# A change to a kernel

A Trainium2 kernel in raw Bass. Each change is traced through the code before it is run; then its result is given, and at the end why.

## The inputs

From the reference program:

~~~python
kernel_name = 'mk_xattn_ffn_d2_seqx_r8_6875d8'
~~~

The reference program's inputs, by name, type and shape:

~~~text
x: float32 [4, 256, 256]
ctx_2048: float32 [4, 256, 256]
L0_xattn_w: float32 [256]
L0_xattn_u: float32 [256]
L0_ffn_kernel: float32 [256, 256]
L0_ffn_bias: float32 [256]
L1_xattn_ln_w: float32 [256]
L1_xattn_ln_b: float32 [256]
L1_xattn_wq: float32 [2048, 256]
L1_xattn_wq_scale: float32 []
L1_xattn_q_in_scale: float32 [256]
L1_xattn_wqx: float32 [2048, 256]
L1_xattn_wqx_scale: float32 []
L1_xattn_qx_in_scale: float32 [256]
L1_xattn_wk: float32 [1024, 256]
L1_xattn_wk_scale: float32 []
L1_xattn_k_in_scale: float32 [256]
L1_xattn_wv: float32 [1024, 256]
L1_xattn_wv_scale: float32 []
L1_xattn_v_in_scale: float32 [256]
L1_xattn_w_kv_x: float32 [2048, 256]
L1_xattn_qln_w: float32 [128]
L1_xattn_qln_b: float32 [128]
L1_xattn_kln_w: float32 [128]
L1_xattn_kln_b: float32 [128]
L1_xattn_qxln_w: float32 [128]
L1_xattn_qxln_b: float32 [128]
L1_xattn_kxln_w: float32 [128]
L1_xattn_kxln_b: float32 [128]
L1_xattn_wproj: float32 [256, 4096]
L1_xattn_proj_w_scale: float32 []
L1_xattn_proj_in_scale: float32 []
L1_xattn_proj_smooth: float32 [4096]
L1_ffn_conv_w: float32 [256, 2]
L1_ffn_Wq: float32 [256, 128]
L1_ffn_Wk: float32 [256, 128]
L1_ffn_Wv: float32 [256, 256]
L1_ffn_Wg: float32 [256, 256]
L1_ffn_router_w: float32 [16, 16, 2]
L1_ffn_Wout: float32 [256, 256]
~~~

## The kernel

This version passes the check below. Parts that the changes do not touch are left out, as marked.

~~~python
from contextlib import ExitStack
import math
import numpy as np
import concourse.bass as bass
from concourse import mybir
ALU = mybir.AluOpType
ACT = mybir.ActivationFunctionType
F32 = mybir.dt.float32
F32R = mybir.dt.float32r
BF16 = mybir.dt.bfloat16
U16 = mybir.dt.uint16
AX_X = mybir.AxisListType.X
RMAX = bass.bass_isa.ReduceOp.max
P = 128
EPS = 1e-5
ROUND = 1.5 * 2.0 ** 23
QMAX = 127.0
FP8_MAX = 448.0
FP8_TINY = 2.0 ** -6
FP8_SHIFT = 1.5 * 2.0 ** 4
EXP_BITS = 0x7F80
NEG_INF = -1e38
class Chain:
    def __init__(self, engine, semaphore):
        self.engine, self.semaphore, self.count = engine, semaphore, 0
    def add(self, instruction):
        self.count += 1
        instruction.then_inc(self.semaphore, 1)
        return self.count
    def wait(self, count=None):
        self.engine.wait_ge(self.semaphore, self.count if count is None else count)
def build_program(nc, a, out):
    B, S, D = a["x"].shape
    NT, KT = S // P, D // P
    HEADS = a["L1_xattn_wq"].shape[0] // P
    G = a["L1_xattn_wk"].shape[0] // P
    HPG = HEADS // G
    UNITS = B * G
    CAT = a["L1_xattn_wproj"].shape[1]
    assert (NT, KT, HPG) == (2, 2, 2) and S == D == 256 and CAT == 2 * HEADS * P
    SCALE = 1.0 / math.sqrt(P)
# ... lines 42 to 45 left out
    with main:
        def sem(name):
            return main.enter_context(nc.semaphore(name))
        def sb(name, shape, dt=F32, stack=main):
            return stack.enter_context(nc.sbuf_tensor(name, shape, dt))
# ... lines 51 to 70 left out
        NROWS = sum(k for _, k in rows)
# ... lines 72 to 78 left out
        def vc(name, c=0, n=1):
            o = place[name][0] + c
            return vec[:, o:o + n]
        IN_SCALES = [f"L1_xattn_{n}_in_scale" for n in ("q", "qx", "k", "v")]
        early = ExitStack()
        def eb(name, shape, dt=F32):
            return sb(name, shape, dt, early)
        WQ = [eb(f"WQ{i}", [P, 2, KT, 6 * P], F32R) for i in range(2)]
        WC = eb("WC", [P, KT, G, 2 * P])
# ... lines 88 to 99 left out
        WP = eb("WP", [P, CAT // P, D], BF16)
# ... lines 101 to 106 left out
        QT = [eb(f"QT{i}", [P, 2, HPG * S]) for i in range(2)]
# ... lines 108 to 110 left out
        V = [eb(f"V{i}", [P, 2, NT, P + 4]) for i in range(2)]
# ... lines 112 to 119 left out
        early.close()
        late = ExitStack()
        def lb(name, shape, dt=F32):
            return sb(name, shape, dt, late)
        W3 = lb("W3", [P, KT, 3 * D + H3])
        WK3 = lb("WK3", [P, B - 1, KT, D // 2])
# ... lines 126 to 148 left out
        bsq = lb("bsq", [P, T8, D])
        oT = lb("oT", [P, KT, B, S])
        late.close()
        smooth_dram = nc.dram_tensor("smooth_inverse", (CAT,), F32, kind="Internal").ap()
        wq_dram = nc.dram_tensor("wq_split", (G, P, 2 * KT * 6 * P), F32, kind="Internal").ap()
        bank = [main.enter_context(nc.psum_tensor(f"bank{i}", [P, 512], F32)) for i in range(8)]
        QB, SB, OB, XB = bank[0:4], bank[4:6], bank[6], bank[7]
        XBb = XB[:].bitcast(BF16)
        def slot(i):
            return tmp[:, i].rearrange("p (c n) -> p c n", c=KT)
        OX, PX, QX = slot(0), slot(1), slot(2)
        Kk, A2, E2, No, Aw, Ew = (slot(i)[:, :, 0:S] for i in range(3, 9))
        Y = No
        hb, craw = Ew, E2
        kern, kscaled = (Pt[:, 0, i].rearrange("p (k f) -> p k f", k=KT) for i in range(2))
        kdiag = Qn[:, 0, 0:2 * KT, :]
        X2 = XB[:].rearrange("p (a n) -> p a n", a=2)
        w16 = [w[:].rearrange("p j d -> p (j d)").bitcast(BF16).rearrange("p (j d e) -> p j d e", j=8, e=2)[:, :, :, 1] for w in wst]
        y4f, e4f = (tmp[:, i:i + 2].rearrange("p a n -> p (a n)").bitcast(BF16)[:, 0:4 * KT * S] for i in (3, 5))
        y4 = y4f.rearrange("p (j c n) -> p j c n", j=4, c=KT)
        lnT = PX[:, :, 1:S + 1]
        xqb, xqT = (tmp[:, i].bitcast(BF16)[:, 0:NT * D].rearrange("p (a n) -> p a n", a=2) for i in (3, 4))
        TURN_BANK = (QB[2], QB[3], QB[0])
        GUARD_BANK = (QB[2], QB[3])
        HEAD_BANK = ((QB[1], QB[2], QB[3], SB[1]), (SB[0], OB, SB[1], QB[0]), (SB[0], OB, SB[1], QB[0]), (SB[0], OB, SB[1], XB))
        OUT_W = 4
        ROUNDS = (
            ((4, 0), (4, 1), (4, 2)), ((4, 3), (5, 0), (5, 1)), ((5, 2), (5, 3), (6, 0)), ((6, 1), (6, 2), (6, 3)),
            ((7, 0), (7, 1), (7, 2)), ((7, 3), (0, OUT_W), (1, OUT_W)), ((2, OUT_W), (3, OUT_W), (4, OUT_W)),
            ((5, OUT_W), (6, OUT_W), (7, OUT_W)))
        def round_of(u, i):
            return (ROUNDS[u][i],) if u < G else ()
        def halves_of(g):
            return WQ[g] if g < 2 else stage
        def out_weights(g):
            return (w16[g // 2 % 2][:, 4 * (g % 2):4 * (g % 2) + 4, :]).rearrange("p (x o) f -> p x o f", x=2)
        def weigh_bank(u, t):
            return QB[3] if u == UNITS - 1 and t else OB
        def head(t, h):
            return QB[2 * t][:, h * P:(h + 1) * P] if h < 4 else QB[2 * t + 1][:, (h - 4) * 2 * P:(h - 4) * 2 * P + P]
        T3B = (QB[1], QB[0], QB[1], SB[1])
        P3A, P3B, OT3B, OUT3B = (QB[0], QB[2]), (QB[3], QB[1]), (SB[1], SB[0], QB[1], QB[3]), (OB, XB, QB[0], QB[2])
        LAST_OUT = SB
        fin = h3
        V0, G0, R0, K0 = D // 2, D // 2 + D, D // 2 + 2 * D, D // 2 + 2 * D + H3
        def rows3(buffer, l):
            return buffer[:, l * NT:(l + 1) * NT]
        def heads(buffer, l):
            return rows3(buffer, l).rearrange("p t (h d) -> p (t h) d", d=DV3)
        names = (
            "x_loaded x_rest_loaded ctx_loaded rows_loaded vecs_loaded kern_loaded bias_loaded smooth_loaded wst0_loaded "
            "wst1_loaded wp0_loaded wp1_loaded ism0_loaded ism1_loaded w3_loaded rw_loaded smooth_stored wq_stored wq01_stored "
            "wq0_loaded wq1_loaded out_stored "
            "consts_ready rowsT_done vec_ready inv_ready insw_ready smooth_inverted kernT_done kscale_ready kdiag_ready "
            "kspread_done skb_ready kq_ready "
            "wT_done cT3_done pT_done w_evac wc_evac wl_ready wp_evac "
            "ln_var ln_rstd h_ready h1_ready z_ready "
            "kT_done k_evac cT_done v_evac wkv_o_ready no_ready ew_ready diff_ready exp_ready ev_ready p_ready ap_ready "
            "den_ready y_ready yT_done x1_ready "
            "xq_ready xqT_done xqT_evac ffn_done ffn_read zT_done lnT_evac y4_ready xq4_ready "
            "qkv_done v_ready ss_ready rs_ready norm_done tr_done qt_evac hi_ready kxh_ready qxh_ready smax_done "
            "max_ready diag_ready st_done exp_done pv_done o_evac cq_ready cT2_done catT_evac proj_done x3_ready "
            "ve3_ready pw3_ready h3_ready h3T_done h3T_evac conv_ready silu_ready proj3_done qkv3_evac rotated dl_ready "
            "th_done sq_ready vs_ready sd_ready sd_done wv3_ready wk3_ready head_rstd_ready og_ready o_ready last_o_ready oT_done oT_evac out_done "
            "fin_ready "
            "dve_chain pool_chain")
        s = {n: sem(n) for n in names.split()}
        block = main.enter_context(nc.Block())
        def ahead(u):
            b, g = divmod(u, G)
            b += 1 + (g + 1) // G
            return (b, (g + 1) % G) if b < B else None
        @block.sync
        def _(sp):
# ... lines 223 to 227 left out
            def weights(g):
                i = g % 2
                if g >= 2:
                    sp.wait_ge(s["wT_done"], 3 * (g - 1))
                    sp.wait_ge(s["cT3_done"], g - 1)
                for w, r0, n, blk in (("wq", g * HPG * P, HPG, 0), ("wqx", g * HPG * P, HPG, 2), ("wk", g * P, 1, 4),
                                      ("wv", g * P, 1, 5), ("w_kv_x", g * P, 1, 6), ("w_kv_x", (G + g) * P, 1, 7)):
                    sp.dma_start(wst[i][:, blk:blk + n],
                                 a[f"L1_xattn_{w}"][r0:r0 + n * P, :].rearrange("(j p) d -> p j d", p=P)
                                 ).then_inc(s[f"wst{i}_loaded"], 16)
            def load_out_weights(g):
                i = g // 2 % 2
                if g < 4:
                    sp.wait_ge(s["wT_done"], 3 * (7 + i))
                    sp.wait_ge(s["cT3_done"], 7 + i)
                else:
                    sp.wait_ge(s["pT_done"], g - 2)
                for j in range(2):
# ... lines 246 to 250 left out
            def store_weights(g):
                sp.wait_ge(s["w_evac"], 8 * (g + 1))
                sp.wait_ge(s["wl_ready"], 3 * (g + 1))
                sp.dma_start(wq_dram[g], halves_of(g)[:].bitcast(F32).rearrange("p a k c -> p (a k c)")
                             ).then_inc(s["wq_stored" if g >= 2 else "wq01_stored"], 16)
            def load_smooth(u):
                g = u % G
                if u >= 2:
                    sp.wait_ge(s["o_evac"], 4 * (u - 1))
                sp.dma_start(ism[:, u % 2], smooth_dram.rearrange("(x f) -> x f", x=2)[:, g * HPG * P:(g + 1) * HPG * P]
                             .partition_broadcast(P)).then_inc(s[f"ism{u % 2}_loaded"], 16)
            def load_weights(u):
                g = u % G
                sp.wait_ge(s["qkv_done"], 4 * (u - 1))
                if u < G:
                    sp.wait_ge(s["wq01_stored"], 32)
                    sp.wait_ge(s["wq_stored"], 16 * (g - 1))
                else:
                    sp.wait_ge(s["wq_stored"], 16 * (G - 2))
                sp.dma_start(WQ[u % 2][:].bitcast(F32).rearrange("p a k c -> p (a k c)"), wq_dram[g]).then_inc(s[f"wq{u % 2}_loaded"], 16)
# ... lines 271 to 331 left out
        def _(pe):
            reader = {}
            def free(o):
                if o.name in reader:
                    pe.wait_ge(*reader.pop(o.name))
            def transposes(outs, ins, idt, done, read, o=XB):
                free(o)
                for d, i in zip(outs, ins):
                    last = nc.tensor.transpose(d, i, idt)
                last.then_inc(s[done], 1)
                reader[o.name] = read
            def cols(t, n=P):
                return [t[:, j * n:(j + 1) * n] for j in range(4)]
            def turn_h(b):
                pe.wait_ge(s["h_ready"], b + 1)
                transposes(cols(XB), [hb[:, t, c * P:(c + 1) * P] for c in range(KT) for t in range(NT)], ident[:],
                           "kT_done", (s["k_evac"], b + 1))
            def turn_context(b, o=XB):
                pe.wait_ge(s["ctx_loaded"], 16 * (b + 1))
                transposes(cols(o), [craw[:, t, c * P:(c + 1) * P] for c in range(KT) for t in range(NT)], ident[:],
                           "cT_done", (s["v_evac"], b + 1), o)
            def turn_y(b):
                pe.wait_ge(s["y_ready"], b + 1)
                transposes(cols(XB), [Y[:, c, t * P:(t + 1) * P] for t in range(NT) for c in range(KT)], ident[:],
                           "yT_done", (s["x1_ready"], b + 1))
            def turn_xq(b):
                pe.wait_ge(s["xq_ready"], b + 1)
                transposes(cols(XBb), [xqb[:, t, c * P:(c + 1) * P] for c in range(KT) for t in range(NT)], identb[:],
                           "xqT_done", (s["xqT_evac"], b + 1))
            def ffn(b):
                free(XB)
                if b == 0:
                    pe.wait_ge(s["kq_ready"], 1)
                for t in range(NT):
                    for k in range(KT):
                        last = nc.tensor.matmul(XB[:, t * D:(t + 1) * D], xqT[:, k, t * P:(t + 1) * P], kq[:, k, :],
                                                start=k == 0, stop=k == KT - 1)
                last.then_inc(s["ffn_done"], 1)
                reader[XB.name] = (s["ffn_read"], b + 1)
            def turn_z(b):
                pe.wait_ge(s["z_ready"], b + 1)
                transposes(cols(XB), [hb[:, t, c * P:(c + 1) * P] for c in range(KT) for t in range(NT)], ident[:],
                           "zT_done", (s["lnT_evac"], b + 1))
            def kernel_scales():
                pe.wait_ge(s["kern_loaded"], 16)
                for c in range(KT):
                    for k in range(KT):
                        last = nc.tensor.transpose(QB[0][:, (c * KT + k) * P:(c * KT + k + 1) * P],
                                                   kern[:, k, c * P:(c + 1) * P], ident[:])
                last.then_inc(s["kernT_done"], 1)
            def spread_scales():
                pe.wait_ge(s["kdiag_ready"], 1)
                nc.tensor.matmul(QB[0][:], onesf[:], kdiag.rearrange("p a b -> p (a b)"), start=True, stop=True
                                 ).then_inc(s["kspread_done"], 1)
                reader[QB[0].name] = (s["kq_ready"], 1)
            def weights(g, n, o=XB):
                i = g % 2
                free(o)
                if n < 4:
                    pe.wait_ge(s[f"wst{i}_loaded"], 96 * (g // 2 + 1))
                if n < 3:
                    for k in range(KT):
                        for j in range(2):
                            h = 2 * n + j
                            last = nc.tensor.matmul(o[:, (2 * k + j) * P:(2 * k + j + 1) * P], w16[i][:, h, k * P:(k + 1) * P],
                                                    cenb[:] if h < 5 else identb[:], start=True, stop=True)
                    last.then_inc(s["wT_done"], 1)
                    reader[o.name] = (s["wl_ready"], 3 * g + n + 1)
                elif n == 3:
                    for k in range(KT):
# ... lines 402 to 404 left out
                    last.then_inc(s["cT3_done"], 1)
                    reader[o.name] = (s["wc_evac"], g + 1)
                else:
                    pe.wait_ge(s[f"wp{g // 2 % 2}_loaded"], 64 * (g // 4 + 1))
                    w = out_weights(g)
# ... lines 410 to 414 left out
                    last.then_inc(s["pT_done"], 1)
                    reader[o.name] = (s["wp_evac"], g + 1)
            def project_head(u, t, p):
                b, g = divmod(u, G)
                w0, n = ((0, 2 * P), (2 * P, 2 * P), (4 * P, P), (5 * P, P))[p]
                o, o0 = QB[2 * t + (p >= 2)], w0 % (4 * P)
                ts = slice(t * P, (t + 1) * P)
                for m, (k, part) in enumerate((k, part) for k in range(KT) for part in range(2)):
                    last = nc.tensor.matmul(o[:, o0:o0 + n], xq[b % 2][:, p, k, ts], WQ[u % 2][:, part, k, w0:w0 + n],
                                            start=m == 0, stop=m == 2 * KT - 1)
                return last
            def project_context(u, t):
                b, g = divmod(u, G)
                for k in range(KT):
                    last = nc.tensor.matmul(QB[2 * t + 1][:, 2 * P:4 * P], vT[b % 2][:, k, t * P:(t + 1) * P], WC[:, k, g, :],
                                            start=k == 0, stop=k == KT - 1)
                return last
            def weights_ready(u):
                if u < 2:
                    pe.wait_ge(s["wl_ready"], 3 * (u + 1))
                else:
                    pe.wait_ge(s[f"wq{u % 2}_loaded"], 16 * (u // 2))
                if u < G:
                    pe.wait_ge(s["wc_evac"], u + 1)
            def project(u, t):
                b, g = divmod(u, G)
                if t == 0:
                    weights_ready(u)
                    pe.wait_ge(s["qt_evac"], 4 * u)
                    if g == 0:
                        pe.wait_ge(s["v_evac"], b + 1)
                else:
                    pe.wait_ge(s["max_ready"], 4 * u - 1)
                for p in range(2):
# ... lines 449 to 459 left out
            def project_first_context():
                pe.wait_ge(s["v_evac"], 1)
                pe.wait_ge(s["wc_evac"], 1)
                for t in range(NT):
                    free(QB[2 * t + 1])
                    project_context(0, t)
            def project_first():
                free(QB[0])
                free(QB[2])
                weights_ready(0)
                for p in range(4):
                    pe.wait_ge(s["xq4_ready"], p + 1)
                    for t in range(NT):
                        last = project_head(0, t, p)
                        if p == 1 and t == 0:
                            last.then_inc(s["qkv_done"], 1)
                        if p == 3:
                            last.then_inc(s["qkv_done"], t + 1)
            def turn(u):
                pe.wait_ge(s["norm_done"], NT * (u + 1))
                pe.wait_ge(s["v_ready"], 2 * (u + 1))
                for o, heads in zip(TURN_BANK, ((0, 1), (4, 5), (2, 3))):
                    for j, h in enumerate(heads):
                        for t in range(NT):
                            last = nc.tensor.transpose(o[:, (j * NT + t) * P:(j * NT + t + 1) * P], Qn[:, t, h, :], ident[:])
                    last.then_inc(s["tr_done"], 1)
            def guard(u, x):
                if x == 0:
                    pe.wait_ge(s["hi_ready"], 2 * (u + 1))
                else:
                    pe.wait_ge(s["kxh_ready"], u + 1)
                    pe.wait_ge(s["qxh_ready"], u + 1)
                for t in range(NT):
                    o = GUARD_BANK[t]
                    if x:
                        pe.wait_ge(s["max_ready"], 4 * u + 1 + t)
                    elif t:
                        pe.wait_ge(s["qt_evac"], 4 * u + 3)
                    for h in range(HPG):
                        last = nc.tensor.matmul(o[:, h * S:(h + 1) * S], QTh[:, x, h * S + t * P:h * S + (t + 1) * P],
                                                KTh[:, x, :], start=True, stop=True)
                    last.then_inc(s["smax_done"], 1)
            def scores(u, x, t):
                n = 4 * u + 2 * x + t
                o = SB[n % 2]
                free(o)
                if n >= 2:
                    pe.wait_ge(s["exp_done"], n - 1)
                if t == 0:
                    pe.wait_ge(s["qt_evac"], 4 * (u + 1))
                    pe.wait_ge(s["diag_ready"], 2 * u + x + 1)
                nc.tensor.matmul(o[:], KTt[u % 2][:, x, t * P:(t + 1) * P], QT[u % 2][:, x, :], start=True, stop=False)
                nc.tensor.matmul(o[:], onesb[:], diag[u % 2][:, x].rearrange("p a b -> p (a b)"), start=False, stop=True
                                 ).then_inc(s["st_done"], 1)
            def weigh(u, x, t):
                n = 4 * u + 2 * x + t
                o = weigh_bank(u, t)
                if o is OB:
                    free(OB)
                if n:
                    pe.wait_ge(s["o_evac"], n if u < UNITS - 1 else n - 1)
                pe.wait_ge(s["exp_done"], 4 * u + 2 * x + 2)
                if o is not OB:
                    pe.wait_ge(s["max_ready"], 4 * UNITS)
                for h in range(HPG):
                    for k in range(NT):
                        last = nc.tensor.matmul(o[:, h * (P + 2):h * (P + 2) + P + 1],
                                                Pt[:, x, k, h * S + t * P:h * S + (t + 1) * P], V[u % 2][:, x, k, 0:P + 1],
                                                start=k == 0, stop=k == NT - 1)
                last.then_inc(s["pv_done"], 1)
            def turn_outputs(u):
                pe.wait_ge(s["cq_ready"], u + 1)
                free(XB)
                c4 = Cb[u % 2][:].rearrange("p (t x h c) -> p t x h c", t=NT, x=2, h=HPG)
                for x in range(2):
                    for h in range(HPG):
                        for t in range(NT):
                            j = (x * HPG + h) * NT + t
                            last = nc.tensor.transpose(XBb[:, j * P:(j + 1) * P], c4[:, t, x, h, :], identb[:])
                last.then_inc(s["cT2_done"], 1)
                reader[XB.name] = (s["catT_evac"], u + 1)
            def project_out(b, t):
                if t == 0:
                    free(XB)
                    pe.wait_ge(s["wp_evac"], G)
                for f in range(CAT // P):
                    last = nc.tensor.matmul(XB[:, t * D:(t + 1) * D], catT[:, f, t * P:(t + 1) * P], WP[:, f, :],
                                            start=f == 0, stop=f == CAT // P - 1)
                if t == NT - 1:
                    last.then_inc(s["proj_done"], 1)
                    reader[XB.name] = (s["x3_ready"], b + 1)
            def project_last(t, before):
                if before:
                    pe.wait_ge(s["exp_done"], 4 * UNITS - 1 + t)
                    pe.wait_ge(s["catT_evac"], UNITS - 1)
                if t == 0 and not before:
                    pe.wait_ge(s["catT_evac"], UNITS)
                fs = [f for f in range(CAT // P) if (f % HEADS < HEADS - HPG) == before]
                for f in fs:
                    last = nc.tensor.matmul(LAST_OUT[t][:, 0:D], catT[:, f, t * P:(t + 1) * P], WP[:, f, :],
                                            start=f == 0, stop=f == CAT // P - 1)
                if not before and t == NT - 1:
                    last.then_inc(s["proj_done"], 1)
            pe.wait_ge(s["consts_ready"], 1)
# ... lines 564 to 607 left out
            def project3(l):
                if l == 0:
                    pe.wait_ge(s["w3_loaded"], 80)
                    pe.wait_ge(s["wv3_ready"], 1)
                    pe.wait_ge(s["max_ready"], 4 * UNITS)
                    pe.wait_ge(s["o_evac"], 4 * UNITS)
                    pe.wait_ge(s["h3T_evac"], 3)
                else:
                    pe.wait_ge(s["wk3_ready"], l)
                pe.wait_ge(s["silu_ready"], l + 1)
                wk = W3[:, :, K0:K0 + D // 2] if l == 0 else WK3[:, l - 1]
                for t in range(NT):
                    m = l * NT + t
                    A_, B_ = P3A[m % 2], P3B[m % 2]
# ... lines 622 to 636 left out
            def turn_outputs3(l):
                pe.wait_ge(*(s["o_ready"], l + 1) if l < B - 1 else (s["last_o_ready"], 1))
                if l == 0:
                    pe.wait_ge(s["h3T_evac"], B)
# ... lines 641 to 649 left out
            def project_out3(l):
                pe.wait_ge(s["oT_evac"], l + 1)
                for t in range(NT):
                    for k in range(KT):
                        last = nc.tensor.matmul(OUT3B[l][:, t * D:(t + 1) * D], oT[:, k, l, t * P:(t + 1) * P],
                                                Wo[:, k, :], start=k == 0, stop=k == KT - 1)
                last.then_inc(s["out_done"], 1)
            for u in range(UNITS - 1):
                b, g = divmod(u, G)
                nb, step = ahead(u) or (None, None)
                scores(u, 0, 0)
                if (u + 1) % G == 0:
# ... lines 662 to 673 left out
                weigh(u, 0, 0)
                if u >= 1 and not (g == 1 and b):
                    turn_outputs(u - 1)
                scores(u, 1, 1)
# ... lines 678 to 733 left out
        def _(act):
            A = nc.scalar.activation
# ... lines 736 to 752 left out
            def over_scales(b, ps):
                act.wait_ge(s["lnT_evac"], b + 1)
                if b == 0:
                    act.wait_ge(s["inv_ready"], 1)
                for p in ps:
                    for c in range(KT):
                        last = A(y4[:, p, c], lnT[:, c], ACT.Copy, scale=vc("in_inverse", p * KT + c))
                    last.then_inc(s["y4_ready"], 1)
            def turned_h(b):
                act.wait_ge(s["kT_done"], b + 1)
                A(Kk, X2, ACT.Copy).then_inc(s["k_evac"], 1)
            def turned_context(b, o=XB):
                act.wait_ge(s["cT_done"], b + 1)
                if b >= 2:
                    act.wait_ge(s["qkv_done"], 4 * G * (b - 1))
                A(vT[b % 2][:], o[:].rearrange("p (a n) -> p a n", a=2), ACT.Copy).then_inc(s["v_evac"], 1)
            def turned_xq(b):
                act.wait_ge(s["xqT_done"], b + 1)
                A(xqT, XBb[:, 0:KT * S].rearrange("p (k t) -> p k t", k=KT), ACT.Copy).then_inc(s["xqT_evac"], 1)
            def turned_z(b):
                act.wait_ge(s["zT_done"], b + 1)
                for c in range(KT):
                    last = A(lnT[:, c], X2[:, c], ACT.Identity, scale=vc("L1_xattn_ln_w", c), bias=vc("L1_xattn_ln_b", c))
                last.then_inc(s["lnT_evac"], 1)
            def weights(g, n, o=XB):
                x2 = o[:].rearrange("p (k c) -> p k c", k=KT)
                if n < 3:
# ... lines 780 to 797 left out
            def exps(u, x, t):
                n = 4 * u + 2 * x + t
                act.wait_ge(s["st_done"], n + 1)
                if u:
                    act.wait_ge(s["pv_done"], 4 * (u - 1) + 2 * x + 2)
                A(Pt[:, x, t], SB[n % 2][:], ACT.Exp, scale=SCALE).then_inc(s["exp_done"], 1)
            def values(u, t):
                act.wait_ge(s["qkv_done"], 4 * u + 2 * t + 2)
                if u >= 2 and t == 0:
                    act.wait_ge(s["pv_done"], 4 * (u - 1))
                A(V[u % 2][:, :, t, 0:P], QB[2 * t + 1][:].rearrange("p (x j c) -> p x j c", x=2, j=2)[:, :, 1, :], ACT.Copy
                  ).then_inc(s["v_ready"], 1)
            def squares(u, t):
                for n, heads in ((1, (0, 1, 2, 3)), (2, (4, 5))):
                    act.wait_ge(s["qkv_done"], 4 * u + 2 * t + n)
                    if n == 1 and u:
                        act.wait_ge(s["rs_ready"], NT * (u - 1) + t + 1)
                    for h in heads:
                        last = A(square[:, t, h], head(t, h), ACT.Square, accum_out=ss[:, t, h:h + 1])
                last.then_inc(s["ss_ready"], 1)
# ... lines 818 to 830 left out
            def outputs(u):
                g = u % G
                act.wait_ge(s["cT2_done"], u + 1)
                if g == 0 and u:
                    act.wait_ge(s["proj_done"], u // G)
                A(catT[:].rearrange("p (x f) t -> p x f t", x=2)[:, :, g * HPG:(g + 1) * HPG, :].rearrange("p x f t -> p x (f t)"),
                  XBb.rearrange("p (x r) -> p x r", x=2), ACT.Copy).then_inc(s["catT_evac"], 1)
# ... lines 838 to 847 left out
            act.wait_ge(s["kspread_done"], 1)
            A(skb[:], QB[0][:, 0:D], ACT.Copy).then_inc(s["skb_ready"], 1)
            for n in range(4):
                weights(1, n, HEAD_BANK[1][n])
# ... lines 852 to 868 left out
            def turned3(l):
                act.wait_ge(s["h3T_done"], l + 1)
                A(hT[:, :, l, :], T3B[l][:].rearrange("p (k t) -> p k t", k=KT), ACT.Copy).then_inc(s["h3T_evac"], 1)
            def silu3(l):
                act.wait_ge(s["conv_ready"], l + 1)
                A(cv[:, :, l, :], cv[:, :, l, :], ACT.Silu).then_inc(s["silu_ready"], 1)
            def projected3(m):
                act.wait_ge(s["proj3_done"], 2 * m + 1)
                A_, B_ = P3A[m % 2], P3B[m % 2]
                qs = qkr[:, m, 0, :] if m < NT else q3[:, m, :]
                A(qs, A_[:, 0:D // 2], ACT.Silu).then_inc(s["qkv3_evac"], 1)
                A(qkr[:, m, 1, :], A_[:, G0:2 * D], ACT.Copy)
                A(v3[:, m, :], A_[:, V0:V0 + D], ACT.Copy).then_inc(s["qkv3_evac"], 1)
                act.wait_ge(s["proj3_done"], 2 * m + 2)
                A(dl[:, m // NT, m % NT * H3:(m % NT + 1) * H3], B_[:, D:D + H3], ACT.Copy)
                A(g3[:, m, :], B_[:, 0:D], ACT.Silu).then_inc(s["qkv3_evac"], 1)
            def route3(l):
                act.wait_ge(s["dl_ready"], l + 1)
                A(cf[:, l], cf[:, l], ACT.Tanh, scale=0.5).then_inc(s["th_done"], 1)
            def squares3(l):
                act.wait_ge(s["sq_ready"], l + 1)
                A(rows3(bsq, l), rows3(o3, l), ACT.Square).then_inc(s["vs_ready"], 1)
            def turned_outputs3(l):
                act.wait_ge(s["oT_done"], l + 1)
                A(oT[:, :, l, :], OT3B[l][:].rearrange("p (k t) -> p k t", k=KT), ACT.Copy).then_inc(s["oT_evac"], 1)
# ... lines 894 to 995 left out
            def norm(b, n):
                pool.wait_ge(s["ln_var"], 3 * b + n + 1)
                gp.tensor_tensor(lnr[:, n, :], lnv[:, n, :], mhalf[:, 0:NT], ALU.pow).then_inc(s["ln_rstd"], 1)
            def differences(b):
                o0, o1 = OX[:, :, 0:S], OX[:, :, 1:S + 1]
                pool.wait_ge(s["wkv_o_ready"], b)
                gp.tensor_tensor(A2, o0, o1, ALU.subtract).then_inc(s["diff_ready"], 1)
                pool.wait_ge(s["cT_done"], b + 1)
                gp.tensor_tensor(E2, Kk, o1, ALU.subtract).then_inc(s["diff_ready"], 1)
                pool.wait_ge(s["no_ready"], b)
                gp.tensor_tensor(Aw, o0, No, ALU.subtract).then_inc(s["diff_ready"], 1)
            def weighted_values(b):
                pool.wait_ge(s["exp_ready"], 4 * b + 2)
                pool.wait_ge(s["ew_ready"], b + 1)
                pool.wait_ge(s["diff_ready"], 3 * b + 3)
                pool.wait_ge(s["v_evac"], b + 1)
                gp.tensor_tensor(No, E2, vT[b % 2][:], ALU.mult).then_inc(s["ev_ready"], 1)
            def output_terms(b):
                pool.wait_ge(s["exp_ready"], 4 * b + 4)
                pool.wait_ge(s["p_ready"], b + 1)
                if b:
                    chain.add(gp.tensor_tensor(E2, Aw, QX[:, :, 0:S], ALU.mult))
                chain.add(gp.tensor_tensor(No, Ew, vT[b % 2][:], ALU.mult))
                if b:
                    chain.wait(chain.count - 1)
                    gp.tensor_tensor(E2, E2, Ew, ALU.add).then_inc(s["den_ready"], 1)
                chain.wait()
                gp.tensor_tensor(A2, Aw, PX[:, :, 0:S], ALU.mult).then_inc(s["ap_ready"], 1)
            def powers(u, t):
                pool.wait_ge(s["ss_ready"], NT * u + t + 1)
                if u:
                    pool.wait_ge(s["norm_done"], NT * (u - 1) + t + 1)
                chain.add(gp.tensor_scalar(ve[:, t], ss[:, t], 1.0 / P, EPS, ALU.mult, ALU.add))
                chain.wait()
                gp.tensor_tensor(rs[:, t, :], ve[:, t, :], mhalf[:, 0:6], ALU.pow).then_inc(s["rs_ready"], 1)
            def half(u):
                pool.wait_ge(s["qt_evac"], 4 * u + 3)
                if u:
                    pool.wait_ge(s["smax_done"], 4 * u)
                gp.tensor_copy(KTh[:, 1, :], KTt[u % 2][:, 1, :]).then_inc(s["kxh_ready"], 1)
            def diagonals(u, x):
                pool.wait_ge(s["max_ready"], 4 * u + 2 * x + 2)
                if u >= 2 and x == 0:
                    pool.wait_ge(s["st_done"], 4 * (u - 1))
                gp.tensor_tensor(diag[u % 2][:, x], identb[:].unsqueeze(1).to_broadcast([P, HPG * NT, P]),
                                 nm[u % 2][:, x].rearrange("p h t -> p (h t)").unsqueeze(2).to_broadcast([P, HPG * NT, P]),
                                 ALU.mult).then_inc(s["diag_ready"], 1)
# ... lines 1043 to 1055 left out
            def power3(l0, l1, n):
                pool.wait_ge(s["ve3_ready"], n)
                gp.tensor_tensor(pw3[:, l0 * NT:l1 * NT], ve3[:, l0 * NT:l1 * NT], mhalf[:, 0:(l1 - l0) * NT], ALU.pow
                                 ).then_inc(s["pw3_ready"], 1)
# ... lines 1060 to 1093 left out
            def rotate(l, src, dst, done):
                x1, x2 = src[:, :, :, 0:half3], src[:, :, :, half3:DK3]
                cos, sin = (cs[:, l, j, :].unsqueeze(1).unsqueeze(1).to_broadcast([P, 2, H3, half3]) for j in range(2))
                r0, r1, r2, r3_ = (rot[:, j].rearrange("p (a w d) -> p a w d", a=2, d=half3) for j in range(4))
                for o, x, y in ((r0, x1, cos), (r1, x2, sin), (r2, x2, cos), (r3_, x1, sin)):
                    chain.add(gp.tensor_tensor(o, x, y, ALU.mult))
                chain.wait(chain.count - 2)
                chain.add(gp.tensor_tensor(dst[:, :, :, 0:half3], r0, r1, ALU.subtract))
                chain.wait(chain.count - 1)
                gp.tensor_tensor(dst[:, :, :, half3:DK3], r2, r3_, ALU.add).then_inc(s[done], 1)
                chain.wait()
            def rotate_weights3(l):
                if l == 1:
                    pool.wait_ge(s["w3_loaded"], 80)
                rotate(l, W3[:, :, K0:K0 + D // 2].rearrange("p k (h d) -> p k h d", d=DK3),
                       WK3[:, l - 1].rearrange("p k (h d) -> p k h d", d=DK3), "wk3_ready")
                pool.wait_ge(s["wk3_ready"], l)
            def rotate3(l):
                pool.wait_ge(s["qkv3_evac"], 3 * (NT * l + 1) + 1)
                rotate(l, rows3(q3, l).rearrange("p t (h d) -> p t h d", d=DK3),
                       rows3(qkr, l)[:, :, 0, :].rearrange("p t (h d) -> p t h d", d=DK3), "rotated")
                pool.wait_ge(s["rotated"], l)
            def weigh3(l):
                pool.wait_ge(s["sq_ready"], l + 1)
                gp.tensor_tensor(rows3(g3, l), rows3(g3, l), rows3(o3, l), ALU.mult).then_inc(s["og_ready"], 1)
            def gate3(l):
                if l == 0:
                    pool.wait_ge(s["head_rstd_ready"], 1)
                    pool.wait_ge(s["og_ready"], B - 1)
                    pool.wait_ge(s["vs_ready"], B - 1)
                gp.tensor_tensor(heads(o3, l), heads(g3, l), r3[:, l].unsqueeze(2).to_broadcast([P, NT * H3, DV3]), ALU.mult
                                 ).then_inc(s["o_ready"], 1)
# ... lines 1126 to 1134 left out
        def _(dve):
            v = nc.vector
            ch = Chain(dve, s["dve_chain"])
            def link(ins):
                ch.add(ins)
                ch.wait()
            def ln_stats(b, n, eps_mul, eps_add):
                for t in range(NT):
                    ch.add(v.bn_stats(lnst[:, t, :], xs[:, b, t, :]))
                ch.wait()
                for t in range(NT):
                    ch.add(v.bn_aggr(lnm[:, n, t, :], lnst[:, t, :]))
                ch.wait()
                v.tensor_scalar(lnv[:, n, :], lnm[:, n, :, 1], eps_mul, eps_add, ALU.mult, ALU.add).then_inc(s["ln_var"], 1)
            def ln_apply(b, n, done):
                dve.wait_ge(s["ln_rstd"], 3 * b + n + 1)
                for t in range(NT):
                    last = v.tensor_scalar(hb[:, t, :], xs[:, b, t, :], lnm[:, n, t, 0:1], lnr[:, n, t:t + 1],
                                           ALU.subtract, ALU.mult)
                    if t < NT - 1:
                        ch.add(last)
                last.then_inc(s[done], 1)
            def scale_of(amax, scale, inverse):
                link(v.tensor_scalar(inverse, amax, 0.0, None, ALU.is_equal))
                link(v.scalar_tensor_tensor(out=scale, in0=amax, scalar=1.0 / QMAX, in1=inverse, op0=ALU.mult, op1=ALU.add))
                link(v.reciprocal(inverse, scale))
            def early(b, step):
                if step == 0:
                    dve.wait_ge(*((s["x_loaded"], 16) if b == 0 else (s["x_rest_loaded"], 16 * (B - 1))))
                    ln_stats(b, 0, 1.0, EPS)
                if step == 1:
# ... lines 1166 to 1211 left out
            def middle(b, step):
# ... lines 1213 to 1224 left out
                if step == 5:
# ... lines 1226 to 1228 left out
                    for t in range(NT):
                        last = v.scalar_tensor_tensor(out=hb[:, t, :], in0=XB[:, t * D:(t + 1) * D], scalar=fq[:, 1, t:t + 1],
                                                      in1=skb[:], op0=ALU.mult, op1=ALU.mult)
                        if t < NT - 1:
# ... lines 1233 to 1281 left out
            def denominator():
                dve.wait_ge(s["exp_ready"], 4)
                ch.wait()
                link(v.tensor_tensor(Kk, Aw, QX[:, :, 0:S], ALU.mult))
                link(v.tensor_tensor(Kk, Kk, Ew, ALU.add))
                ch.add(v.reciprocal(Kk, Kk))
# ... lines 1288 to 1300 left out
            def vectors():
# ... lines 1302 to 1311 left out
                dve.wait_ge(s["kernT_done"], 1)
                link(v.tensor_reduce(fq[:, 2, :], QB[0][:].rearrange("p (c d) -> p c d", c=KT), AX_X, ALU.max,
                                     apply_absolute_value=True))
                link(v.tensor_scalar(fq[:, 1, :], fq[:, 2, :], 0.0, None, ALU.is_equal))
# ... lines 1316 to 1318 left out
            def quantised_kernel():
                dve.wait_ge(s["kspread_done"], 1)
                dve.wait_ge(s["skb_ready"], 1)
                link(v.tensor_tensor(kscaled, kern, QB[0][:, D:2 * D].unsqueeze(1).to_broadcast([P, KT, D]), ALU.mult))
                v.tensor_scalar(kq[:], kscaled, ROUND, -ROUND, ALU.add, ALU.add).then_inc(s["kq_ready"], 1)
            def quantised_bias():
                dve.wait_ge(s["bias_loaded"], 16)
                link(v.tensor_reduce(fq[:, 6, 0:1], bqb[:], AX_X, ALU.max, apply_absolute_value=True))
                scale_of(fq[:, 6, 0:1], fq[:, 7, 0:1], fq[:, 7, 1:2])
                link(v.tensor_scalar(bqb[:], bqb[:], fq[:, 7, 1:2], None, ALU.mult))
                link(v.tensor_scalar(bqb[:], bqb[:], ROUND, -ROUND, ALU.add, ALU.add))
                link(v.tensor_scalar(bqb[:], bqb[:], fq[:, 7, 0:1], None, ALU.mult))
            def inverses():
                dve.wait_ge(s["smooth_loaded"], 16)
                v.reciprocal(smooth_inv[:], smooth[:]).then_inc(s["smooth_inverted"], 1)
                for p in range(4):
                    ch.add(v.reciprocal(vc("in_inverse", p * KT, KT), vc(IN_SCALES[p], 0, KT)))
                ch.wait()
                v.tensor_tensor(vc("pscale"), vc("L1_xattn_proj_w_scale"), vc("L1_xattn_proj_in_scale"), ALU.mult
                                ).then_inc(s["inv_ready"], 1)
            def low_weights(g, n, o=XB):
                if n < 3:
                    to, x2 = halves_of(g), o[:].rearrange("p (k c) -> p k c", k=KT)
                    dve.wait_ge(s["w_evac"], 8 * g + (2, 4, 8)[n])
                    if g >= 3 and n == 0:
                        dve.wait_ge(s["wq_stored"], 16 * (g - 2))
                    for p, c0, w in ((n, 2 * n * P, 2 * P),) if n < 2 else ((2, 4 * P, P), (3, 5 * P, P)):
                        for k in range(KT):
                            i0 = c0 - 2 * n * P
                            last = v.scalar_tensor_tensor(out=to[:, 1, k, c0:c0 + w], in0=x2[:, k, i0:i0 + w],
                                                          scalar=vc("in_weight", p * KT + k),
                                                          in1=to[:, 0, k, c0:c0 + w].bitcast(F32),
                                                          op0=ALU.mult, op1=ALU.subtract)
                            if not (p != 2 and k == KT - 1):
                                ch.add(last)
                    last.then_inc(s["wl_ready"], 1)
            def fp8_step(f, e):
                link(v.tensor_scalar(e.bitcast(U16), f.bitcast(U16), EXP_BITS, None, ALU.bitwise_and))
                link(v.tensor_scalar(e, e, FP8_TINY, FP8_SHIFT, ALU.max, ALU.mult))
            def normalise(u, t):
                dve.wait_ge(s["rs_ready"], NT * u + t + 1)
                dve.wait_ge(s["v_ready"], NT * u + t + 1)
                if u:
                    dve.wait_ge(s["tr_done"], 3 * u)
                ch.add(v.tensor_tensor(Qn[:, t, 0:4, :], QB[2 * t][:].rearrange("p (h d) -> p h d", h=4),
                                       rs[:, t, 0:4].unsqueeze(2).to_broadcast([P, 4, P]), ALU.mult))
                v.tensor_tensor(Qn[:, t, 4:6, :], QB[2 * t + 1][:].rearrange("p (x j c) -> p x j c", x=2, j=2)[:, :, 0, :],
                                rs[:, t, 4:6].unsqueeze(2).to_broadcast([P, 2, P]), ALU.mult).then_inc(s["norm_done"], 1)
            def halves(u):
                q, k = QT[u % 2], KTt[u % 2]
                if u:
                    dve.wait_ge(s["smax_done"], 4 * u)
                dve.wait_ge(s["qt_evac"], 4 * u + 1)
                v.tensor_copy(QTh[:, 0, :], q[:, 0, :]).then_inc(s["hi_ready"], 1)
                dve.wait_ge(s["qt_evac"], 4 * u + 2)
                v.tensor_copy(KTh[:, 0, :], k[:, 0, :]).then_inc(s["hi_ready"], 1)
            def maxima(u, x, t):
                dve.wait_ge(s["smax_done"], 4 * u + 2 * x + t + 1)
                if u >= 2 and x == 0 and t == 0:
                    dve.wait_ge(s["diag_ready"], 2 * (u - 1))
                v.tensor_reduce(nm[u % 2][:, x, :, t], GUARD_BANK[t][:].rearrange("p (h t) -> p h t", h=HPG), AX_X, ALU.max,
                                negate=True).then_inc(s["max_ready"], 1)
            def outputs(u, x, t):
                n = 4 * u + 2 * x + t
                if x == 0 and t == 0:
                    dve.wait_ge(s[f"ism{u % 2}_loaded"], 16 * (u // 2 + 1))
                    if u >= 2:
                        dve.wait_ge(s["cT2_done"], u - 1)
                dve.wait_ge(s["pv_done"], n + 1)
                o = weigh_bank(u, t)
                c4 = Cb[u % 2][:].rearrange("p (t x h c) -> p t x h c", t=NT, x=2, h=HPG)
                link(v.reciprocal(ro[:, x, t, :], o[:, 0:HPG * (P + 2)].rearrange("p (h c) -> p h c", h=HPG)[:, :, P]))
                for h in range(HPG):
                    last = v.scalar_tensor_tensor(out=c4[:, t, x, h, :], in0=o[:, h * (P + 2):h * (P + 2) + P],
                                                  scalar=ro[:, x, t, h:h + 1], in1=ism[:, u % 2, x, h * P:(h + 1) * P],
                                                  op0=ALU.mult, op1=ALU.mult)
                    if h < HPG - 1:
                        ch.add(last)
                last.then_inc(s["o_evac"], 1)
            def quantise(u):
                c = Cb[u % 2]
                ch.wait()
                dve.wait_ge(s["o_evac"], 4 * (u + 1))
                link(v.tensor_scalar(c[:], c[:], FP8_MAX, -FP8_MAX, ALU.min, ALU.max))
                link(v.tensor_scalar(Ce[:].bitcast(U16), c[:].bitcast(U16), EXP_BITS, None, ALU.bitwise_and))
                link(v.tensor_scalar(Ce[:], Ce[:], FP8_TINY, FP8_SHIFT, ALU.max, ALU.mult))
                link(v.tensor_tensor(c[:], c[:], Ce[:], ALU.add))
                v.tensor_tensor(c[:], c[:], Ce[:], ALU.subtract).then_inc(s["cq_ready"], 1)
            def residual(b):
                dve.wait_ge(s["proj_done"], b + 1)
                if b < B - 1:
                    v.scalar_tensor_tensor(out=xs[:, b], in0=X2, scalar=vc("pscale"), in1=xs[:, b], op0=ALU.mult, op1=ALU.add
                                           ).then_inc(s["x3_ready"], 1)
                else:
                    for t in range(NT):
                        last = v.scalar_tensor_tensor(out=xs[:, b, t], in0=LAST_OUT[t][:, 0:D], scalar=vc("pscale"),
                                                      in1=xs[:, b, t], op0=ALU.mult, op1=ALU.add)
                        if t < NT - 1:
                            ch.add(last)
                    last.then_inc(s["x3_ready"], 1)
            early(0, 0)
            middle(0, 0)
            vectors()
            first_differences()
            early(0, 2)
            early(0, 3)
# ... lines 1425 to 1458 left out
            def stats3(l0, l1):
                dve.wait_ge(s["x3_ready"], l1)
                ms = range(l0 * NT, l1 * NT)
                for m in ms:
                    ch.add(v.bn_stats(st3[:, m, :], xs[:, m // NT, m % NT, :]))
                ch.wait()
                for m in ms:
                    ch.add(v.bn_aggr(mv3[:, m, :], st3[:, m, :]))
                ch.wait()
                v.tensor_scalar(ve3[:, l0 * NT:l1 * NT], mv3[:, l0 * NT:l1 * NT, 1], EPS, None, ALU.add).then_inc(s["ve3_ready"], 1)
            def normalise3(l0, l1, n):
                dve.wait_ge(s["pw3_ready"], n)
                if l0 == 0:
                    dve.wait_ge(s["qkv_done"], 4 * UNITS)
                for m in range(l0 * NT, l1 * NT):
                    last = v.tensor_scalar(h3[:, m, :], xs[:, m // NT, m % NT, :], mv3[:, m, 0:1], pw3[:, m:m + 1],
                                           ALU.subtract, ALU.mult)
                    if m % NT == NT - 1:
                        last.then_inc(s["h3_ready"], 1)
                    else:
                        ch.add(last)
            def convolve3(l):
# ... lines 1481 to 1510 left out
            def route3(l):
                dve.wait_ge(s["qkv3_evac"], 3 * NT * (l + 1))
                v.scalar_tensor_tensor(out=cf[:, l], in0=dl[:, l], scalar=-1.0, in1=dl[:, l], op0=ALU.mult, op1=ALU.max
                                       ).then_inc(s["dl_ready"], 1)
                link(v.tensor_scalar(sel[:, l], dl[:, l], 0.0, None, ALU.is_ge))
# ... lines 1516 to 1535 left out
            def mix3(l):
                m = l + 1
                e = NT * D
                o = rows3(o3, l).rearrange("p t d -> p (t d)")
                pv = o if l == 0 else big[:, 0:m * e]
                first = v.tensor_tensor(pv.rearrange("p (q d) -> p q d", d=DV3),
                                        v3[:, 0:m * NT, :].rearrange("p m (h d) -> p (m h) d", d=DV3),
# ... lines 1543 to 1553 left out
            def head_rstd3():
                dve.wait_ge(s["sd_done"], 1)
                v.reciprocal(r3[:, 0:B - 1], r3[:, 0:B - 1]).then_inc(s["head_rstd_ready"], 1)
            def variance3(l):
                dve.wait_ge(s["vs_ready"], l + 1)
                dve.wait_ge(s["sq_ready"], l + 1)
                link(v.tensor_reduce(m3[:, l], heads(bsq, l), AX_X, ALU.add))
                v.tensor_scalar(m3[:, l], m3[:, l], 1.0 / DV3, EPS, ALU.mult, ALU.add).then_inc(s["sd_ready"], 1)
            def gate3(l):
                dve.wait_ge(s["sd_done"], 2)
                link(v.reciprocal(r3[:, l], r3[:, l]))
                v.tensor_tensor(heads(o3, l), heads(g3, l), r3[:, l].unsqueeze(2).to_broadcast([P, n3, DV3]), ALU.mult
                                ).then_inc(s["last_o_ready"], 1)
            def weigh3(l):
                dve.wait_ge(s["sq_ready"], l + 1)
                ch.add(v.tensor_tensor(rows3(g3, l), rows3(g3, l), rows3(o3, l), ALU.mult))
            def finish3(l):
                dve.wait_ge(s["out_done"], l + 1)
                v.tensor_tensor(rows3(fin, l), OUT3B[l][:].rearrange("p (t d) -> p t d", t=NT), xs[:, l],
                                ALU.add).then_inc(s["fin_ready"], 1)
# ... lines 1574 to 1647 left out
_X = "L1_xattn_"
_INS = (["x", "ctx_2048", "L0_ffn_kernel", "L0_ffn_bias"] + [_X + n for n in ("wq", "wqx", "wk", "wv", "w_kv_x", "wproj", "proj_smooth")]
        + ["L1_ffn_" + n for n in ("Wq", "Wk", "Wv", "Wg", "router_w", "Wout")])
_VECTORS = (["L0_xattn_w", "L0_xattn_u"] + [_X + n for n in ("ln_w", "ln_b", "q_in_scale", "qx_in_scale", "k_in_scale", "v_in_scale")]
            + [f"{_X}{n}ln_{e}" for e in "wb" for n in ("q", "qx", "k", "kx")])
_SCALARS = [f"{_X}{n}_scale" for n in ("wq", "wqx", "wk", "wv", "proj_w", "proj_in")]
def kernel(**inputs):
# ... lines 1655 to 1664 left out
    for name, x in given.items():
        x = _np.ascontiguousarray(x)
        arrays[f"in_{name}"] = x
        args[name] = nc.dram_tensor(f"in_{name}", x.shape, _mybir.dt.from_np(x.dtype), kind="ExternalInput").ap()
    shape = _np.shape(inputs["x"])
    out = nc.dram_tensor("out", shape, _mybir.dt.float32, kind="ExternalOutput").ap()
# ... lines 1671 to 1674 left out
~~~

## The check

Each version is built for the chip and then run in the instruction-level simulator with its race detector on. The run must end, and the outputs must be finite and agree with the reference within bounds. A version can fail by a data race, a semaphore race, a deadlock, NaN or inf, wrong values, a read of memory that it has not written, or a refusal by the build. The simulator fills memory that was never written with NaN and refuses most reads of bytes that still belong to an earlier tile.

## Change 1, to the kernel above

~~~diff
--- before.py
+++ after.py
@@ -182,8 +182,10 @@
             return WQ[g] if g < 2 else stage
         def out_weights(g):
             return (w16[g // 2 % 2][:, 4 * (g % 2):4 * (g % 2) + 4, :]).rearrange("p (x o) f -> p x o f", x=2)
-        def weigh_bank(u, t):
-            return QB[3] if u == UNITS - 1 and t else OB
+        def weigh_bank(u, x, t):
+            if u == UNITS - 1:
+                return QB[3] if t else OB
+            return XB if u >= G and x and t else OB
         def head(t, h):
             return QB[2 * t][:, h * P:(h + 1) * P] if h < 4 else QB[2 * t + 1][:, (h - 4) * 2 * P:(h - 4) * 2 * P + P]
         T3B = (QB[1], QB[0], QB[1], SB[1])
@@ -513,13 +515,16 @@
                                  ).then_inc(s["st_done"], 1)
             def weigh(u, x, t):
                 n = 4 * u + 2 * x + t
-                o = weigh_bank(u, t)
-                if o is OB:
-                    free(OB)
+                o = weigh_bank(u, x, t)
+                if o is OB or o is XB:
+                    free(o)
                 if n:
-                    pe.wait_ge(s["o_evac"], n if u < UNITS - 1 else n - 1)
+                    late = u == UNITS - 1 or o is XB or (u > G and x == 0 and t == 0)
+                    pe.wait_ge(s["o_evac"], n - 1 if late else n)
+                if o is XB:
+                    reader[XB.name] = (s["o_evac"], n + 1)
                 pe.wait_ge(s["exp_done"], 4 * u + 2 * x + 2)
-                if o is not OB:
+                if o is QB[3]:
                     pe.wait_ge(s["max_ready"], 4 * UNITS)
                 for h in range(HPG):
                     for k in range(NT):
@@ -1385,7 +1390,7 @@
                     if u >= 2:
                         dve.wait_ge(s["cT2_done"], u - 1)
                 dve.wait_ge(s["pv_done"], n + 1)
-                o = weigh_bank(u, t)
+                o = weigh_bank(u, x, t)
                 c4 = Cb[u % 2][:].rearrange("p (t x h c) -> p t x h c", t=NT, x=2, h=HPG)
                 link(v.reciprocal(ro[:, x, t, :], o[:, 0:HPG * (P + 2)].rearrange("p (h c) -> p h c", h=HPG)[:, :, P]))
                 for h in range(HPG):
~~~

### Trace

1. The diff, hunk by hunk.
 - Hunk 1: `weigh_bank` takes x. Last unit: QB[3] for t = 1, OB for t = 0. Units G to UNITS-2: XB for x = 1, t = 1. Otherwise OB.
 - Hunk 2: `weigh` on the PE queue calls `free(o)` for OB or XB, waits for `o_evac` n-1 or n by a new flag `late`, registers `reader[XB.name] = (s["o_evac"], n + 1)`, and restricts the `max_ready` wait to QB[3].
 - Hunk 3: `outputs` on DVE reads the bank from the three-argument call.

2. Names and operands. `XB` is `bank[7]`, a tensor with a `.name`, so `free(o)` works as it does for OB. `late` is assigned inside `weigh` and so is local; it is read only under `if n:`. The outer ExitStack `late` is untouched. The slices `o[:, h * (P + 2):h * (P + 2) + P + 1]` reach columns 0:129 and 130:259 of 512 fp32, inside one bank. DVE reads columns 128 and 258 for the reciprocal and 0:128, 130:258 for the product, all of them written. Each DVE instruction has one PSUM tensor input, within the one that the Trainium skill's PSUM page allows. Both printed callers have the new signature.

3. Does accumulation in XB inherit bad bits? For each h the k = 0 matmul has `start=True` and the k = 1 matmul follows at once on the same columns. The h = 1 start clears the bank's bits, but h = 0 is then complete. Later XB users also begin with a start or a transpose. Bits do no harm.

4. OB reuse, by numbers. ROUNDS names eight groups, so take G = 8; the argument is the same for another G.
 - u = 8, n = 32, x = 0, t = 0: `u > G` is false, so the wait is 32. Index 31 was u = 7 in OB, evacuated by count 32. Covered.
 - n = 33, 34: waits 33 and 34; OB again, covered.
 - n = 35: XB, waits 34. OB index 34 is not touched by this write.
 - u = 9, n = 36: `late` holds, waits 35. The last OB writer was index 34, whose evacuation makes the count 35. Index 35 lies in XB. Exact.
 - n = 37: waits 37, so index 36 in OB is drained.

5. The last unit, first trip. n = 4(UNITS-1), wait n-1. The preceding weigh, (UNITS-2, 1, 1), is in XB, so OB's last user is n-2, drained at count n-1. For t = 1, QB[3] keeps its `max_ready` wait of 4 * UNITS, and alternate trips in the last unit see their own bank's previous use two indices back, covered by n-1. Safe.

6. Does the first weigh into XB overwrite data a reader still needs? `free(XB)` pops the last registered reader: for instance `catT_evac` from `turn_outputs`, `k_evac`, `v_evac`, `x1_ready`, `xqT_evac`, `ffn_read`, `lnT_evac` or `x3_ready`. Each is incremented by the engine instruction that finishes reading XB. Thus a transpose's consumer is done before the matmul writes.

7. Does the next XB user wait for DVE's reads of the weigh result? After index 35 the reader is `o_evac` 36. `last.then_inc(s["o_evac"], 1)` sits on the last product of `outputs`; the h = 0 product precedes it on DVE, a strict FIFO queue, and is chained with `ch.add(last)`. The DVE-only ordering is the same one OB relied on: count n+1 released the bank for PE. `transposes`, `ffn`, `turn_outputs` and `project_out` at t = 0 all call `free`. `o_evac` is incremented by DVE alone, one per weigh, so no other increment can meet that wait. No semaphore race.

8. Question: `project_out(b, t)` calls `free(XB)` only when t is 0, and registers its reader only when t is NT-1. If a (u, 1, 1) weigh fell between the two calls, its `free` would find nothing and its columns 0:259 would destroy t = 0's result in columns 0:256. The calls lie in the left-out lines 662 to 733, so their placement cannot be settled. `not (g == 1 and b)` shows that `turn_outputs` is displaced around there, nothing more. Left open.

9. `project_out` gets its wait for `catT_evac` through `free(XB)`. If a weigh pops that reader first, PE has still performed the wait earlier on the same in-order instruction stream, so the ordering to catT survives. The matmul at t = 0 then waits for `o_evac` instead. Closed.

10. Can the new waits form a cycle? An XB user issued after weigh (u, 1, 1) now needs `o_evac` n+1, which needs DVE to have reached `outputs(u, 1, 1)`. If DVE, in program order before that call, waits for that XB user's own signal (`yT_done`, `ffn_done`), the two would wait for ever. Similarly the weigh's `free` could need a DVE read placed after `outputs(u, 1, 1)`. The DVE main sequence (lines 1574 to 1647) and the PE loop body are left out. The visible neighbour, `turn_outputs(u)`, already needs `cq_ready` u+1, which `quantise` raises only after `o_evac` 4(u+1); for it the new wait adds nothing.

11. Does relaxing the wait at (u, 0, 0) drop an ordering used elsewhere? Pt is guarded by `exp_done`. V[u % 2] was written before the `v_ready` that `turn(u)` waits on. Cb reuse is guarded on DVE by `cT2_done`, `ism` by its own `o_evac` wait. None of these printed lines leans on PE having seen n.

12. Bank conflicts: PE writes XB only after the registered reader, and DVE reads it after `pv_done` n+1, attached to the last matmul. ACT's XB reads are behind their own done semaphores, raised after PE's `free`. Nothing printed lets two engines meet in bank 7.

13. Weighing. The counts agree at G, G+1, a middle unit and the last unit, and XB ownership passes through `free` and `reader`. The riskiest new access is the weigh into XB, closed by `free(o)` before it and `reader[XB.name] = (s["o_evac"], n + 1)` for the successor. The remaining exposure is the unseen interleaving of steps 8 and 10, a lost partial projection or a cycle. On the printed lines the forecast is a pass, with deadlock the likeliest alternative.

Verdict before the run: it passes the check (chance of passing: 64 in 100).

### Result

The version passed the check.

## Why change 1 passed

A near version failed with a data race:

~~~text
PsumBankConflict: PSUM bank conflict (core 0): DVE READ(bank6) and the earlier PE WRITE(bank6) both use PSUM bank 6, partitions 0-31, and nothing orders them: the earlier instruction is PE instruction #1210 and engine DVE is only synchronized with PE instructions through #1204.
Prior Instruction I-1984 :  PE Matmult out=[dt.float32@bank6_set+130:[[512, 128], [1, 129]]] in=[dt.float32@V1_set+132:[[528, 128], [1, 129]], dt.float32@Pt_set+896:[[2048, 128], [1, 128]]] start_tensor_calc=False stop_tensor_calc=True tile_size=(128, 128) tile_position=(0, 0)  update:S[pv_done]++1
[cut]
~~~

From that version to this one:

~~~diff
--- before.py
+++ after.py
@@ -520,5 +520,6 @@
                     free(o)
                 if n:
-                    pe.wait_ge(s["o_evac"], n if o is OB and u <= G else n - 1)
+                    late = u == UNITS - 1 or o is XB or (u > G and x == 0 and t == 0)
+                    pe.wait_ge(s["o_evac"], n - 1 if late else n)
                 if o is XB:
                     reader[XB.name] = (s["o_evac"], n + 1)
~~~

The place most easily broken is OB (bank6) inside a unit past G. The rule is from the code: a weigh into OB must wait until the last OB use is drained, since `outputs` reads the bank until its last product raises `o_evac`. On its own, a wait of n-1 is enough only if index n-1 lies in another bank. For u > G that holds at x = 0, t = 0, where the preceding weigh went to XB, so `late = u == UNITS - 1 or o is XB or (u > G and x == 0 and t == 0)` grants it there; before the last unit (u, 0, 1) and (u, 1, 0) keep n.

The near version's `n if o is OB and u <= G else n - 1` gave n-1 to every weigh past G. Its message shows the result: the matmul writes bank6+130 from `V1_set+132` and `Pt_set+896`. Offset 132 means x = 0, k = 1; 896 = 512 + 384 means k = 1, h = 1, t = 1. So it is (u, 0, 1) of an odd u, waiting for `o_evac` 4u while index 4u, also in OB, was unread. DVE, synchronized only through #1204, was likely in `outputs(u, 0, 0)`. The PSUM page says such a meeting of PE and DVE raises an error on the chip; not run.

XB's own reuse is closed by `free(o)` and `reader[XB.name] = (s["o_evac"], n + 1)`.

The trace in hindsight. The forecast was right. Step 4 decided it: with G taken as 8, n = 36 waits 35 because index 35 is in XB, while n = 37 waits 37 because index 36 is in OB. That second count is the one that the near version lost. Step 5 also recounts: in the last unit OB and QB[3] alternate, so n-1 covers the use two indices back.

Steps 8 and 10 rested on the left-out PE loop and DVE sequence. The pass settles both for this run: no weigh spoiled a half-finished `project_out`, and no cycle formed. The `ffn_read` and `x1_ready` increments in step 6 are also in left-out lines.

To carry over. When some uses of a single-buffered PSUM bank move to another bank and a wait is relaxed by one, check for each index which bank the preceding index used, and relax only where it differs or where another wait already passed by the writer covers that read.
